# A change to a kernel

A Trainium2 kernel in raw Bass. Each change is traced through the code before it is run; then its result is given, and at the end why.

## The inputs

From the reference program:

~~~python
kernel_name = 'mk_macaron_d1_jaxref_r8_110c62'
~~~

The reference program's inputs, by name, type and shape:

~~~text
L0_attn_hidden_states: float32 [1, 2048, 128]
L0_attn_Wq: float32 [128, 128]
L0_attn_Wk: float32 [128, 128]
L0_attn_Wv: float32 [128, 128]
L0_attn_Wg: float32 [128, 128]
L0_attn_Wo: float32 [128, 128]
L0_attn_sk_w1: float32 [128, 16]
L0_attn_sk_w2: float32 [16, 256]
L0_attn_sk_b2: float32 [256]
L0_attn_sv_w1: float32 [128, 16]
L0_attn_sv_w2: float32 [16, 256]
L0_attn_sv_b2: float32 [256]
L0_attn_gnorm_w: float32 [32]
L0_ffn_shared_gate: float32 [256, 128]
L0_ffn_shared_up: float32 [256, 128]
L0_ffn_shared_down: float32 [128, 256]
L0_ffn_gate_w: float32 [8, 128, 256]
L0_ffn_up_w: float32 [8, 128, 256]
L0_ffn_down_w: float32 [8, 256, 128]
L0_ffn_router_w: float32 [8, 128]
L0_ffn_routing_bias: float32 [8]
~~~

## The kernel

This version passes the check below. Parts that the changes do not touch are left out, as marked.

~~~python
from contextlib import ExitStack
import numpy as np
import concourse.bass as bass
from concourse import mybir
ALU = mybir.AluOpType
ACT = mybir.ActivationFunctionType
F32 = mybir.dt.float32
F16 = mybir.dt.float16
BF16 = mybir.dt.bfloat16
U32 = mybir.dt.uint32
AX_X = mybir.AxisListType.X
P = 128
T = 2048
D = 128
NC = T // P
GT = 4
NG = NC // GT
GW = GT * P
ER = 8
E = ER + 1
I = 256
IH = I // P
EW = 3 * I
H = 4
DK = D // H
M = 64
LOW = 16
HM = H * M
EPS = 1e-5
CLAMP = 32.0
XS = 64.0
WS = 64.0
HS = 16.0
WF = 3
SPF = NG * E
C_ID = 0
# ... lines 37 to 44 stand in the diff
def constants():
    half = DK // 2
    inv = np.float32(1.0) / np.float32(10000.0) ** (np.arange(half, dtype=np.float32) / np.float32(half))
    angle = np.arange(T, dtype=np.float32)[:, None] * inv.astype(np.float32)[None, :]
    row = np.arange(P)
    out = np.zeros((P, C_END), np.float32)
    out[:, C_ID:C_ID + P] = np.eye(P)
# ... lines 52 to 58 stand in the diff
        out[:, at:at + NC * half] = table.reshape(P, NC * half)
    return out
def macaron_kernel(nc, x_in, consts, w_ffn, w_router, router_bias, w_qkvg, w_low, w_slots, w_out, gnorm, out):
    x_d = x_in.rearrange("(g c p) d -> g p c d", p=P, c=GT)
    out_d = out.rearrange("(g c p) d -> g p c d", p=P, c=GT)
    with ExitStack() as ctx:
        def sb(name, shape, dt=F32):
            return ctx.enter_context(nc.sbuf_tensor(name, shape, dt))
        def sem(name):
            return ctx.enter_context(nc.semaphore(name))
        x = sb("x", [P, NC, D])
        cst = sb("cst", [P, C_END])
        wf = sb("wf", [P, WF, EW])
        wsc = sb("wsc", [P, EW])
# ... lines 73 to 79 stand in the diff
        wqkvg = sb("wqkvg", [P, 4 * D])
        wlow = sb("wlow", [P, 2 * LOW])
        wqkvg_hi = sb("wqkvg_hi", [P, 4 * D], F16)
        wqkvg_lo = sb("wqkvg_lo", [P, 4 * D], F16)
        wlow_hi = sb("wlow_hi", [P, 2 * LOW], F16)
        wlow_lo = sb("wlow_lo", [P, 2 * LOW], F16)
        wslots_hi = sb("wslots_hi", [P, 2 * HM], F16)
        wslots_lo = sb("wslots_lo", [P, 2 * HM], F16)
        tri16 = sb("tri16", [P, P], BF16)
        rest16 = sb("rest16", [P, P], BF16)
        head16 = sb("head16", [P, H, P], F16)
        zero16 = sb("zero16", [P, HM + 4 * DK], F16)
        ident16 = sb("ident16", [P, P], F16)
        wslots = sb("wslots", [P, 2 * HM])
# ... lines 94 to 97 left out
        rstd = sb("rstd", [P, NG, GT])
        shift = sb("shift", [P, NG, GT])
        xn = sb("xn", [P, 2, GT, D])
        xt_hi = sb("xt_hi", [P, T], F16)
        xt_lo = sb("xt_lo", [P, T], F16)
        score_z = sb("score_z", [P, NC, ER])
        score = sb("score", [P, NC, ER])
        top = sb("top", [P, NC, 8])
        top_at = sb("top_at", [P, NC, 8], U32)
        top_af = sb("top_af", [P, NC, 2])
        top_sum = sb("top_sum", [P, NC])
        top_inv = sb("top_inv", [P, NC])
        share = sb("share", [P, NC, 2])
        pick = sb("pick", [P, 2, NC, ER])
        wts = sb("wts", [P, NC, E])
# ... lines 113 to 116 left out
        low_hi = sb("low_hi", [P, T], F16)
# ... lines 118 to 156 left out
        var_e = sb("var_e", [P, NC])
        power = sb("power", [P, NC])
        o2 = sb("o2", [P, D])
        o3 = sb("o3", [P, D])
# ... lines 161 to 167 stand in the diff
        qk_t_ps = qk_ps[:, P:3 * P].bitcast(F16)
        logit_ps, o_ps = s_ps[:, 0:HM], c_ps[:, 0:P]
        vslot_t_ps, pz_t_ps = vturn_ps[:, 0:HM], vturn_ps[:, HM:2 * HM]
        o_t_ps, y_ps = oturn_ps[:, 0:P], oturn_ps[:, P:2 * P]
        ident, tri, rest = cst[:, C_ID:C_ID + P], cst[:, C_TRI:C_TRI + P], cst[:, C_REST:C_REST + P]
        x_loaded = [sem(f"x_loaded{g}") for g in range(NG)]
        consts_loaded = sem("consts_loaded")
        router_loaded = sem("router_loaded")
        experts_loaded = [sem(f"expert{e}_loaded") for e in range(E)]
        attn_loaded = sem("attn_loaded")
        out_written = sem("out_written")
        wscaled, whi_done, wlo_done, wr_split = sem("wscaled"), sem("whi_done"), sem("wlo_done"), sem("wr_split")
        var_done, shift_done = sem("var_done"), sem("shift_done")
        stats_done, mv_done, rstd_done, xn_done = sem("stats_done"), sem("mv_done"), sem("rstd_done"), sem("xn_done")
        xt_turned, xt_hi_done, xt_lo_done = sem("xt_turned"), sem("xt_hi_done"), sem("xt_lo_done")
        router_done, z_done, score_done, route_step = sem("router_done"), sem("z_done"), sem("score_done"), sem("route_step")
# ... lines 184 to 190 stand in the diff
                 "s_done vslot_turned vslot_copied sums_done s_mask_done state_copied logits_done sums_ln sums_guess "
                 "sums_prod sums_inv back_done state_zero "
                 "logit_scaled min_done centred prob_done prob_summed pz_done pinv_done pz_turned p_copied "
                 "a_done a_mask_done o_done o1_done sq_done ss_done o_var_done orstd_done o2_done o3_done o_turned o_copied y_done y_added")
        S = {n: sem(n) for n in names.split()}
        block = ctx.enter_context(nc.Block())
        @block.sync
        def _(sp):
            sp.dma_start(x[:, 0:GT, :], x_d[0]).then_inc(x_loaded[0], 16)
            sp.dma_start(cst[:, :], consts).then_inc(consts_loaded, 16)
            sp.dma_start(wr[:, :], w_router).then_inc(router_loaded, 16)
            sp.dma_start(rbias[:, :], router_bias).then_inc(router_loaded, 16)
# ... lines 203 to 210 stand in the diff
                sp.dma_start(out_d[g], x[:, g * GT:(g + 1) * GT, :]).then_inc(out_written, 16)
            sp.wait_ge(out_written, 16 * NG)
        @block.scalar
        def _(act):
# ... lines 215 to 236 stand in the diff
                    u = IH * s + ih
                    if not (f == 0 and first and g == 0):
                        act.wait_ge(hmul_done, u - 1)
                    act.wait_ge(gate_done, u + 1)
                    act.activation(gate_s[:, ih, :], gate_ps[ih][:, :], ACT.Silu,
                                   scale=1.0 / (XS * WS)).then_inc(silu_done, 1)
                    act.wait_ge(hmul_done, u + 1)
# ... lines 244 to 261 stand in the diff
                act.activation(v_all[:, g * GT:(g + 1) * GT, :], v_ps[g % 2][:, :].rearrange("p (c d) -> p c d", d=D), ACT.Copy,
                               scale=1.0 / (XS * WS)).then_inc(S["v_copied"], 1)
                act.wait_ge(S["g_projected"], g + 1)
                act.activation(gate_raw[:, g * GT:(g + 1) * GT, :], g_ps[g % 2][:, :].rearrange("p (c d) -> p c d", d=D), ACT.Silu,
                               scale=1.0 / (XS * WS)).then_inc(S["gate_silu"], 1)
            def front_a(c, p, n):
                act.wait_ge(S["clip_done"], c + 1)
                if n >= 2:
                    act.wait_ge(S["back_done"], c - 1)
                act.activation(slots[:, p, :], clipped[:, p, :], ACT.Exp, scale=1.0 / WS).then_inc(S["slots_exp"], 1)
                act.activation(slot_b1[:, p, :], clipped[:, p, :], ACT.Exp, scale=1.0 / WS).then_inc(S["slots_b1"], 1)
            def front_b(c, p, n):
                act.wait_ge(S["slots_rest"], c + 1)
                act.activation(slot_b2[:, p, :], slot_r[:, :], ACT.Copy).then_inc(S["slots_b2"], 1)
            def front_c(c, p, n):
# ... lines 277 to 279 left out
                act.activation(qk_hi[:, :], qk[:, p, :], ACT.Copy).then_inc(S["qk_hi_done"], 1)
            def front_e(c, p, n):
# ... lines 282 to 285 left out
                act.activation(qk_t[:, p, :, :], qk_t_ps.rearrange("p (a t) -> p a t", a=4), ACT.Copy).then_inc(S["qk_t_copied"], 1)
                act.activation(q_t[:, p, :], q_t_ps, ACT.Copy).then_inc(S["q_t_copied"], 1)
# ... lines 288 to 292 left out
            def mid_e(c, p, n):
                act.wait_ge(S["sums_ln"], c + 1)
                act.activation(slot_i0[:, :], slot_ln[:, :], ACT.Exp, scale=-1.0).then_inc(S["sums_guess"], 1)
# ... lines 296 to 314 left out
            def mid_c(c, p, n):
# ... lines 316 to 318 left out
                act.activation(prob[:, :], logit_c[:, :], ACT.Exp, scale=-DK ** -0.5).then_inc(S["prob_done"], 1)
            def mid_f(c, p, n):
# ... lines 321 to 323 left out
                act.activation(p_t[:, p, :, :], pz_t_ps.rearrange("p (a b) -> p a b", a=2), ACT.Copy, scale=-1.0).then_inc(S["p_copied"], 1)
            def last_a(c, p, n):
# ... lines 326 to 328 left out
                act.activation(o_t[:, :], o_t_ps, ACT.Copy).then_inc(S["o_copied"], 1)
            def attn_step(i, n):
                front, mid, last, end = stages(i, n)
# ... lines 332 to 347 left out
                if mid:
                    mid_c(*mid)
                if front:
# ... lines 351 to 364 stand in the diff
            nc.gpsimd.memset(power[:, :], -0.5).then_inc(power_set, 1)
            nc.gpsimd.memset(low_hi[:, :], 0.0).then_inc(power_set, 1)
            nc.gpsimd.memset(low_lo[:, :], 0.0).then_inc(power_set, 1)
            nc.gpsimd.memset(state[:, :, :], 0.0).then_inc(power_set, 1)
            nc.gpsimd.memset(zero16[:, :], 0.0).then_inc(power_set, 1)
            pool.wait_ge(power_set, 5)
            def root(dst, src, n):
                if n:
                    pool.wait_ge(rstd_done, n)
# ... lines 374 to 400 stand in the diff
                if n >= 1:
                    pool.wait_ge(S["o3_done"], c)
                nc.gpsimd.tensor_tensor(o_rstd[:, :], o_var[:, :], power[:, 0:H], ALU.pow).then_inc(S["orstd_done"], 1)
# ... lines 404 to 417 stand in the diff
                if n >= 1:
                    pool.wait_ge(S["slots_b3"], c)
                nc.gpsimd.tensor_tensor(slot_r[:, :], slots[:, p, :], slot_b1[:, p, :], ALU.subtract).then_inc(S["slots_rest"], 1)
                pool.wait_ge(S["slots_b2"], c + 1)
                nc.gpsimd.tensor_tensor(slot_b3[:, p, :], slot_r[:, :], slot_b2[:, p, :], ALU.subtract).then_inc(S["slots_b3"], 1)
            def o_gated(c, p, n):
                pool.wait_ge(S["o1_done"], c + 1)
                if n >= 1:
                    pool.wait_ge(S["o3_done"], c)
                nc.gpsimd.tensor_tensor(o2[:, :], o1[:, :], gates[:, c, :], ALU.mult).then_inc(S["o2_done"], 1)
            def attn_step(i, n):
                front, mid, last, end = stages(i, n)
                if front:
                    slot_rests(*front)
                if last:
# ... lines 433 to 463 stand in the diff
                dve.wait_ge(stats_done, m + 1)
                for c in range(GT):
                    i = nc.vector.bn_aggr(mv[:, g, c, :], stats[:, g, c, :])
                i.then_inc(mv_done, 1)
            def centre(f, g):
                dve.wait_ge(rstd_done, NG * f + g + 1)
                if f:
                    dve.wait_ge(xn_done, NG * f)
                nc.vector.scalar_tensor_tensor(shift[:, g, :], mv[:, g, :, 0], -1.0, rstd[:, g, :], ALU.mult,
# ... lines 473 to 522 stand in the diff
                for c in range(2 * j, 2 * j + 2):
                    t = g * GT + c
                    i = nc.vector.scalar_tensor_tensor(x[:, t, :], down_ps[j][:, c % 2 * P:(c % 2 + 1) * P],
                                                       wts[:, t, e:e + 1] if isinstance(e, int) else wts[:, t, bass.ds(e, 1)],
                                                       x[:, t, :], ALU.mult, ALU.add)
                i.then_inc(added, 1)
            def hidden(f, u, ih, first):
                dve.wait_ge(silu_done, u + 1)
                dve.wait_ge(up_done, u + 1)
                if not first:
                    dve.wait_ge(hlo_done, u - 1)
                nc.vector.scalar_tensor_tensor(h32[:, ih, :], up_ps[ih][:, :], HS / (XS * WS), gate_s[:, ih, :],
                                               ALU.mult, ALU.mult).then_inc(hmul_done, 1)
            def rest_of(u, g, ih):
# ... lines 537 to 543 stand in the diff
                    if not (e2 is None and g == 0 and ih == 0):
# ... lines 545 to 560 stand in the diff
                                               low_hi[0:2 * LOW, g * GW:(g + 1) * GW], ALU.mult,
                                               ALU.subtract).then_inc(S["low_lo_done"], 1)
            def rope(c, p, n):
                dve.wait_ge(S["projected"], c + 1)
# ... lines 565 to 574 left out
                nc.vector.tensor_tensor(dst[:, :, 1, :], src[:, :, 0, :],
                                        sin.unsqueeze(1).broadcast_to([P, 2 * H, half]), ALU.mult).then_inc(S["rope_parts"], 1)
# ... lines 577 to 582 left out
                nc.vector.tensor_tensor(to[:, :, 1, :], tc_[:, :, 1, :], dst[:, :, 1, :], ALU.add).then_inc(S["qk_done"], 1)
            def qk_rest(c, p, n):
                dve.wait_ge(S["qk_hi_done"], c + 1)
                dve.wait_ge(S["qk_done"], c + 1)
                nc.vector.tensor_tensor(qk_lo[:, :], qk[:, p, :], qk_hi[:, :], ALU.subtract).then_inc(S["qk_lo_done"], 1)
            def clip(c, p, n):
                dve.wait_ge(S["slots_done"], c + 1)
                if n >= 2:
                    dve.wait_ge(S["slots_b1"], c - 1)
                nc.vector.tensor_scalar(clipped[:, p, :], slots_ps[:, :], CLAMP * WS, -CLAMP * WS, ALU.min,
                                        ALU.max).then_inc(S["clip_done"], 1)
# ... lines 594 to 655 left out
            def norm_b(c, p, n):
# ... lines 657 to 660 left out
                nc.vector.scalar_tensor_tensor(o3[:, :].rearrange("p (h d) -> p h d", h=H), o2[:, :].rearrange("p (h d) -> p h d", h=H),
                                               DK ** 0.5, o_rstd[:, :].unsqueeze(2).broadcast_to([P, H, DK]), ALU.mult,
                                               ALU.mult).then_inc(S["o3_done"], 1)
            def add_y(c, p, n):
                dve.wait_ge(S["y_done"], c + 1)
                nc.vector.tensor_tensor(x[:, c, :], y_ps, x[:, c, :], ALU.add).then_inc(S["y_added"], 1)
            def attn_step(i, n):
                front, mid, last, end = stages(i, n)
# ... lines 669 to 686 left out
                if mid:
                    soft_b(*mid)
                if front:
# ... lines 690 to 723 stand in the diff
                    mm(dst, xt_hi[:, ts], wr_lo[:, :], start=False, stop=False)
                    i = mm(dst, xt_lo[:, ts], wr_hi[:, :], start=False, stop=True)
                i.then_inc(router_done, 1)
            def wcols(parts, e, at, n):
                return parts[:, e, at:at + n]
            def down_half(f, e, g, j):
                s = SPF * f + NG * e + g
# ... lines 731 to 736 stand in the diff
                    for ih in range(IH):
                        at = 2 * I + ih * D
                        for hp, wp in ((h_hi, w_hi), (h_hi, w_lo), (h_lo, w_hi)):
                            i = mm(dst, hp[:, g, ih, c * P:(c + 1) * P], wcols(wp, e, at, D),
                                   start=(k == 0), stop=(k == 3 * IH - 1))
                            k += 1
                i.then_inc(down_done, 1)
            def unit(f, e, g, ih, first):
                u = IH * (SPF * f + NG * e + g) + ih
                if not (f == 0 and first):
                    pe.wait_ge(hmul_done, u - 1)
                ts = slice(g * GW, (g + 1) * GW)
                for at, ps, done in ((ih * P, gate_ps[ih], gate_done), (I + ih * P, up_ps[ih], up_done)):
                    mm(ps[:, :], wcols(w_hi, e, at, P), xt_hi[:, ts], start=True, stop=False)
# ... lines 751 to 757 stand in the diff
                        down_half(f, 0, g - 2, 1)
# ... lines 759 to 783 stand in the diff
                three(low_ps[g % 2], (wlow_hi[:, :], wlow_lo[:, :]), (xt_hi[:, ts], xt_lo[:, ts]), S["low_turned"])
                for ps, at, done, read in ((v_ps[g % 2], 2 * D, "v_projected", "v_copied"), (g_ps[g % 2], 3 * D, "g_projected", "gate_silu")):
                    if g >= 2:
                        pe.wait_ge(S[read], g - 1)
                    for c in range(GT):
                        ts = slice((g * GT + c) * P, (g * GT + c + 1) * P)
                        dst, ws = ps[:, c * D:(c + 1) * D], slice(at, at + D)
                        mm(dst, xt_hi[:, ts], wqkvg_hi[:, ws], start=True, stop=False)
                        mm(dst, xt_hi[:, ts], wqkvg_lo[:, ws], start=False, stop=False)
                        i = mm(dst, xt_lo[:, ts], wqkvg_hi[:, ws], start=False, stop=True)
                    i.then_inc(S[done], 1)
            def project(c, p, n):
                if n >= 1:
                    pe.wait_ge(S["q_t_copied"], c)
                else:
                    pe.wait_ge(S["v_copied"], NG)
                three(qk_ps[:, 0:2 * D], (xt_hi[:, bass.ds(c * P, P)], xt_lo[:, bass.ds(c * P, P)]),
                      (wqkvg_hi[:, 0:2 * D], wqkvg_lo[:, 0:2 * D]), S["projected"])
            def slot_logits(c, p, n):
# ... lines 803 to 809 stand in the diff
            def turn_qk(c, p, n):
                pe.wait_ge(S["qk_lo_done"], c + 1)
                nc.tensor.transpose(q_t_ps, qk[:, p, 0:D], ident)
# ... lines 813 to 815 left out
            def scores(c, p, n):
                pe.wait_ge(S["q_spread"], c + 1)
                if n >= 1:
                    pe.wait_ge(S["logit_scaled"], c)
                else:
                    pe.wait_ge(S["gate_silu"], NG)
                three(s_ps[:, :], (qk_t[:, p, 2, :], qk_t[:, p, 3, :]), (q_heads[:, p, 0, :, :], q_heads[:, p, 1, :, :]), S["s_done"])
# ... lines 823 to 885 left out
            def turn_o(c, p, n):
                pe.wait_ge(S["o3_done"], c + 1)
                if n >= 1:
                    pe.wait_ge(S["y_added"], c)
                nc.tensor.transpose(o_t_ps, o3[:, :], ident).then_inc(S["o_turned"], 1)
# ... lines 891 to 893 left out
            def attn_step(i, n):
                front, mid, last, end = stages(i, n)
# ... lines 896 to 915 left out
                if last:
                    outputs(*last)
                if mid:
# ... lines 919 to 948 stand in the diff
    import concourse.bacc as _bacc
    from concourse import mybir as _mybir
    from concourse.bass_utils import run_bass_kernel_spmd as _run
# ... lines 952 to 961 left out
    arrays = {
# ... lines 963 to 971 left out
        "gnorm": _np.broadcast_to(_np.tile(a["attn_gnorm_w"], H), (P, D)),
# ... lines 973 to 980 left out
~~~

## The check

Each version is built for the chip and then run in the instruction-level simulator with its race detector on. The run must end, and the outputs must be finite and agree with the reference within bounds. A version can fail by a data race, a semaphore race, a deadlock, NaN or inf, wrong values, a read of memory that it has not written, or a refusal by the build. The simulator fills memory that was never written with NaN and refuses most reads of bytes that still belong to an earlier tile.

## Change 1, to the kernel above

~~~diff
--- before.py
+++ after.py
@@ -37,8 +37,7 @@
 C_TRI = C_ID + P
 C_REST = C_TRI + P
 C_HEAD = C_REST + P
-C_PAIR = C_HEAD + H
-C_IOTA = C_PAIR + 2
+C_IOTA = C_HEAD + H
 C_COS = C_IOTA + ER
 C_SIN = C_COS + NC * DK // 2
 C_END = C_SIN + NC * DK // 2
@@ -52,7 +51,6 @@
     out[:, C_TRI:C_TRI + P] = row[:, None] <= row[None, :]
     out[:, C_REST:C_REST + P] = row[:, None] > row[None, :]
     out[:, C_HEAD:C_HEAD + H] = row[:, None] // DK == np.arange(H)[None, :]
-    out[:, C_PAIR:C_PAIR + 2] = -1.0 * (row[:, None] // M == np.arange(2)[None, :])
     out[:, C_IOTA:C_IOTA + ER] = np.arange(ER)[None, :]
     for at, f in ((C_COS, np.cos), (C_SIN, np.sin)):
         table = (f(angle).astype(np.float32) / np.float32(XS * WS)).reshape(NC, P, half).transpose(1, 0, 2)
@@ -73,7 +71,6 @@
         w_hi = sb("w_hi", [P, E, EW], F16)
         w_lo = sb("w_lo", [P, E, EW], F16)
         wr = sb("wr", [P, ER])
-        wrs = sb("wrs", [P, ER])
         wr_hi = sb("wr_hi", [P, ER], F16)
         wr_lo = sb("wr_lo", [P, ER], F16)
         rbias = sb("rbias", [P, ER])
@@ -161,7 +158,8 @@
         o_t = sb("o_t", [P, P])
         bank = [ctx.enter_context(nc.psum_tensor(f"bank{b}", [P, 512], F32)) for b in range(8)]
         gate_ps, up_ps, down_ps = [bank[0], bank[1]], [bank[2], bank[3]], [bank[4], bank[5]]
-        xt_ps, router_ps = [bank[6], bank[7]], bank[7][:, 0:NC * ER]
+        xt_ps = [bank[6:8], bank[6:8], bank[2:4]]
+        router_ps = bank[5][:, 0:NC * ER]
         low_ps, v_ps, g_ps = [b[0:2 * LOW, :] for b in bank[0:2]], bank[2:4], bank[4:6]
         state_ps, sum_ps, qk_ps, slots_ps, s_ps, c_ps, vturn_ps, oturn_ps = bank
         q_t_ps = qk_ps[:, 0:P]
@@ -184,7 +182,7 @@
         gate_done, up_done, silu_done, hmul_done = sem("gate_done"), sem("up_done"), sem("silu_done"), sem("hmul_done")
         hhi_done, hlo_done, down_done, added = sem("hhi_done"), sem("hlo_done"), sem("down_done"), sem("added")
         ones_set, shared_set, power_set = sem("ones_set"), sem("shared_set"), sem("power_set")
-        attn_split, consts_cast = sem("attn_split"), sem("consts_cast")
+        whi0_done, wr_hi_done, wlo0_done = sem("whi0_done"), sem("wr_hi_done"), sem("wlo0_done")
         names = ("low_turned low_hi_done low_lo_done v_projected v_copied g_projected gate_silu gate_ready "
                  "projected slots_done clip_done slots_exp slots_b1 slots_rest slots_b2 slots_b3 rope_parts qk_done "
                  "qk_hi_done qk_lo_done qk_turned qk_t_copied q_t_copied q_spread a_even "
@@ -203,8 +201,10 @@
             for g in range(1, NG):
                 sp.dma_start(x[:, g * GT:(g + 1) * GT, :], x_d[g]).then_inc(x_loaded[g], 16)
             for e in range(1, E):
-                if e >= WF:
-                    sp.wait_ge(wscaled, e - WF + 2)
+                if e == WF:
+                    sp.wait_ge(wlo0_done, 1)
+                elif e > WF:
+                    sp.wait_ge(wscaled, e - WF)
                 sp.dma_start(wf[:, e % WF, :], w_ffn[e]).then_inc(experts_loaded[e], 16)
             for g in range(NG):
                 sp.wait_ge(added, 2 * (SPF + SPF - NG + g + 1))
@@ -215,22 +215,28 @@
             act.dma_start(wf[:, 0, :], w_ffn[0]).then_inc(experts_loaded[0], 16)
             for dst, src in ((wqkvg, w_qkvg), (wlow, w_low), (wslots, w_slots), (wo, w_out), (gn, gnorm)):
                 act.dma_start(dst[:, :], src).then_inc(attn_loaded, 16)
-            def tokens(f):
-                for g in range(NG):
-                    act.wait_ge(shift_done, NG * f + g + 1)
-                    if NG * f + g >= 2:
-                        act.wait_ge(xt_turned, NG * f + g - 1)
-                    for c in range(GT):
-                        i = act.activation(xn[:, g % 2, c, :], x[:, g * GT + c, :], ACT.Identity,
-                                           bias=shift[:, g, c:c + 1], scale=rstd[:, g, c:c + 1])
-                    i.then_inc(xn_done, 1)
-                    act.wait_ge(xt_turned, NG * f + g + 1)
-                    if f == 1 and g == 0:
-                        act.wait_ge(up_done, IH * SPF)
-                    if f == 2 and g == 0:
-                        act.wait_ge(S["slots_done"], NC)
-                    act.activation(xt_hi[:, g * GW:(g + 1) * GW], xt_ps[g % 2][:, :], ACT.Copy,
-                                   scale=XS).then_inc(xt_hi_done, 1)
+            def split_first():
+                act.wait_ge(router_loaded, 32)
+                act.activation(wr_hi[:, :], wr[:, :], ACT.Copy, scale=WS).then_inc(wr_hi_done, 1)
+                act.wait_ge(experts_loaded[0], 16)
+                act.activation(w_hi[:, 0, :], wf[:, 0, :], ACT.Copy, scale=WS).then_inc(whi0_done, 1)
+            def apply(k, g):
+                act.wait_ge(shift_done, NG * k + g + 1)
+                if NG * k + g >= 2:
+                    act.wait_ge(xt_turned, NG * k + g - 1)
+                for c in range(GT):
+                    i = act.activation(xn[:, g % 2, c, :], x[:, g * GT + c, :], ACT.Identity,
+                                       bias=shift[:, g, c:c + 1], scale=rstd[:, g, c:c + 1])
+                i.then_inc(xn_done, 1)
+            def high(k, g):
+                act.wait_ge(xt_turned, NG * k + g + 1)
+                if k == 1:
+                    act.wait_ge(up_done, IH * (NG * (E - 1) + g + 1))
+                if k == 2 and g == 0:
+                    act.wait_ge(S["slots_done"], NC)
+                    act.wait_ge(S["projected"], NC)
+                act.activation(xt_hi[:, g * GW:(g + 1) * GW], xt_ps[k][g % 2][:, :], ACT.Copy,
+                               scale=XS).then_inc(xt_hi_done, 1)
             def step(f, e, g, first):
                 s = SPF * f + NG * e + g
                 for ih in range(IH):
@@ -244,18 +250,23 @@
                     if not (f == 0 and first):
                         act.wait_ge(down_done, 2 * (s - NG) + 2)
                     act.activation(h_hi[:, g, ih, :], h32[:, ih, :], ACT.Copy).then_inc(hhi_done, 1)
-            def ffn(f):
+            def scores(f):
                 act.wait_ge(z_done, f + 1)
                 act.activation(score[:, :, :], score_z[:, :, :], ACT.Sigmoid).then_inc(score_done, 1)
+                act.preload_act_table(ACT.Silu)
+            def ffn(f):
                 for g in range(NG):
                     step(f, 0, g, True)
-                with act.Fori(1, E) as e:
+                with act.Fori(1, E - 1 if f == 0 else E) as e:
                     for g in range(NG):
                         step(f, e, g, False)
+                if f == 0:
+                    for g in range(NG):
+                        step(f, E - 1, g, False)
             def prepare(g):
                 act.wait_ge(S["low_turned"], g + 1)
                 if g == 0:
-                    act.wait_ge(ones_set, 3)
+                    act.wait_ge(ones_set, 2)
                 act.activation(low_hi[0:2 * LOW, g * GW:(g + 1) * GW], low_ps[g % 2], ACT.Copy,
                                scale=1.0 / (XS * WS)).then_inc(S["low_hi_done"], 1)
                 act.wait_ge(S["v_projected"], g + 1)
@@ -351,14 +362,44 @@
                     front_e(*front)
                 if mid:
                     mid_f(*mid)
-            tokens(0)
+            def before(i):
+                if i == NC + 1:
+                    act.preload_act_table(ACT.Sigmoid)
+                    apply(2, 0)
+                    apply(2, 1)
+                if i == NC + 2:
+                    high(2, 0)
+                    apply(2, 2)
+                    high(2, 1)
+            act.preload_act_table(ACT.Sigmoid)
+            split_first()
+            apply(0, 0)
+            apply(0, 1)
+            high(0, 0)
+            apply(0, 2)
+            high(0, 1)
+            apply(0, 3)
+            high(0, 2)
+            high(0, 3)
+            scores(0)
             ffn(0)
-            tokens(1)
-            for g in range(NG):
+            apply(1, 0)
+            apply(1, 1)
+            high(1, 0)
+            apply(1, 2)
+            high(1, 1)
+            apply(1, 3)
+            high(1, 2)
+            prepare(0)
+            high(1, 3)
+            for g in range(1, NG):
                 prepare(g)
             act.preload_act_table_set("natural_log_exp_and_others")
-            attention(act, attn_step)
-            tokens(2)
+            attention(act, attn_step, before)
+            apply(2, 3)
+            high(2, 2)
+            high(2, 3)
+            scores(1)
             ffn(1)
         @block.gpsimd
         def _(pool):
@@ -374,27 +415,21 @@
                 nc.gpsimd.tensor_scalar(var_e[:, 0:dst.shape[1]], src, EPS, None, ALU.add).then_inc(var_done, 1)
                 pool.wait_ge(var_done, n + 1)
                 nc.gpsimd.tensor_tensor(dst, var_e[:, 0:dst.shape[1]], power[:, 0:dst.shape[1]], ALU.pow).then_inc(rstd_done, 1)
-            def tokens(f):
-                for g in range(NG):
+            def tokens(f, first, end):
+                for g in range(first, end):
                     pool.wait_ge(mv_done, NG * f + g + 1)
                     if f and g == 0:
                         pool.wait_ge(xn_done, NG * f)
                     root(rstd[:, g, :], mv[:, g, :, 1], NG * f + g)
-            tokens(0)
-            pool.wait_ge(router_loaded, 32)
-            nc.gpsimd.tensor_scalar(wrs[:, :], wr[:, :], WS, None, ALU.mult).then_inc(wscaled, 1)
-            pool.wait_ge(wscaled, 1)
-            nc.gpsimd.tensor_copy(wr_hi[:, :], wrs[:, :]).then_inc(whi_done, 1)
-            pool.wait_ge(whi_done, 1)
-            nc.gpsimd.tensor_tensor(wr_lo[:, :], wrs[:, :], wr_hi[:, :], ALU.subtract).then_inc(wr_split, 1)
-            for e in range(E):
+            tokens(0, 0, NG)
+            for e in range(1, E):
                 pool.wait_ge(experts_loaded[e], 16)
-                if e:
-                    pool.wait_ge(wlo_done, e)
+                if e > 1:
+                    pool.wait_ge(wlo_done, e - 1)
                 nc.gpsimd.tensor_scalar(wsc[:, :], wf[:, e % WF, :], WS, None, ALU.mult).then_inc(wscaled, 1)
-                pool.wait_ge(wscaled, e + 2)
+                pool.wait_ge(wscaled, e)
                 nc.gpsimd.tensor_copy(w_hi[:, e, :], wsc[:, :]).then_inc(whi_done, 1)
-                pool.wait_ge(whi_done, e + 2)
+                pool.wait_ge(whi_done, e)
                 nc.gpsimd.tensor_tensor(w_lo[:, e, :], wsc[:, :], w_hi[:, e, :], ALU.subtract).then_inc(wlo_done, 1)
             def o_root(c, p, n):
                 pool.wait_ge(S["o_var_done"], c + 1)
@@ -404,14 +439,22 @@
             def split(hi, lo, src, scaled, n):
                 pool.wait_ge(wlo_done, n)
                 nc.gpsimd.tensor_scalar(scaled, src, WS, None, ALU.mult).then_inc(wscaled, 1)
-                pool.wait_ge(wscaled, n + 2)
+                pool.wait_ge(wscaled, n + 1)
                 nc.gpsimd.tensor_copy(hi, scaled).then_inc(whi_done, 1)
-                pool.wait_ge(whi_done, n + 2)
+                pool.wait_ge(whi_done, n + 1)
                 nc.gpsimd.tensor_tensor(lo, scaled, hi, ALU.subtract).then_inc(wlo_done, 1)
             pool.wait_ge(attn_loaded, 80)
-            split(wlow_hi[:, :], wlow_lo[:, :], wlow[:, :], wsc[:, 0:2 * LOW], E)
-            split(wqkvg_hi[:, :], wqkvg_lo[:, :], wqkvg[:, :], wsc[:, 0:4 * D], E + 1)
-            split(wslots_hi[:, :], wslots_lo[:, :], wslots[:, :], wsc[:, 0:2 * HM], E + 2)
+            split(wlow_hi[:, :], wlow_lo[:, :], wlow[:, :], wsc[:, 0:2 * LOW], E - 1)
+            split(wqkvg_hi[:, :], wqkvg_lo[:, :], wqkvg[:, :], wsc[:, 0:4 * D], E)
+            split(wslots_hi[:, :], wslots_lo[:, :], wslots[:, :], wsc[:, 0:2 * HM], E + 1)
+            pool.wait_ge(consts_loaded, 16)
+            nc.gpsimd.tensor_copy(tri16[:, :], tri)
+            nc.gpsimd.tensor_copy(rest16[:, :], rest)
+            nc.gpsimd.tensor_copy(ident16[:, :], ident)
+            nc.gpsimd.tensor_copy(head16[:, :, :], cst[:, C_HEAD:C_HEAD + H].unsqueeze(2).broadcast_to([P, H, P])).then_inc(ones_set, 1)
+            pool.wait_ge(ones_set, 1)
+            nc.gpsimd.memset(low_hi[2 * LOW:2 * LOW + 1, :], 1.0).then_inc(ones_set, 1)
+            pool.wait_ge(ones_set, 2)
             def slot_rests(c, p, n):
                 pool.wait_ge(S["slots_b1"], c + 1)
                 pool.wait_ge(S["slots_exp"], c + 1)
@@ -433,31 +476,34 @@
                     o_gated(*last)
                 if last:
                     o_root(*last)
-            tokens(1)
+            def before(i):
+                if i == NC:
+                    tokens(2, 0, NG - 1)
+            tokens(1, 0, NG)
             for g in range(NG):
                 pool.wait_ge(S["gate_silu"], g + 1)
                 for c in range(g * GT, (g + 1) * GT):
                     i = nc.gpsimd.tensor_tensor(gates[:, c, :], gate_raw[:, c, :], gn[:, :], ALU.mult)
                 i.then_inc(S["gate_ready"], 1)
             pool.wait_ge(S["gate_ready"], NG)
-            attention(pool, attn_step)
-            tokens(2)
+            attention(pool, attn_step, before)
+            tokens(2, NG - 1, NG)
         @block.vector
         def _(dve):
             nc.vector.memset(wts[:, :, 0:1], 0.5 / (WS * HS)).then_inc(shared_set, 1)
-            dve.wait_ge(consts_loaded, 16)
-            nc.vector.tensor_copy(tri16[:, :], tri).then_inc(ones_set, 1)
-            nc.vector.tensor_copy(rest16[:, :], rest)
-            nc.vector.tensor_copy(ident16[:, :], ident)
-            nc.vector.tensor_copy(head16[:, :, :], cst[:, C_HEAD:C_HEAD + H].unsqueeze(2).broadcast_to([P, H, P])).then_inc(ones_set, 1)
-            dve.wait_ge(power_set, 5)
-            nc.vector.memset(low_hi[2 * LOW:2 * LOW + 1, :], 1.0).then_inc(ones_set, 1)
+            def split_first():
+                dve.wait_ge(wr_hi_done, 1)
+                nc.vector.scalar_tensor_tensor(wr_lo[:, :], wr[:, :], WS, wr_hi[:, :], ALU.mult, ALU.subtract).then_inc(wr_split, 1)
+                dve.wait_ge(whi0_done, 1)
+                nc.vector.scalar_tensor_tensor(w_lo[:, 0, :], wf[:, 0, :], WS, w_hi[:, 0, :], ALU.mult, ALU.subtract).then_inc(wlo0_done, 1)
             def moments(f, g):
                 m = NG * f + g
                 if f == 0:
                     dve.wait_ge(x_loaded[g], 16)
-                elif g == 0:
-                    dve.wait_ge(*((added, 2 * SPF) if f == 1 else (S["y_added"], NC)))
+                elif f == 1:
+                    dve.wait_ge(added, 2 * (NG * (E - 1) + g + 1))
+                else:
+                    dve.wait_ge(S["y_added"], GT * (g + 1))
                 for c in range(GT):
                     i = nc.vector.bn_stats(stats[:, g, c, :], x[:, g * GT + c, :])
                 i.then_inc(stats_done, 1)
@@ -473,50 +519,54 @@
                                                ALU.mult).then_inc(shift_done, 1)
             def low_part(f, g):
                 dve.wait_ge(xt_hi_done, NG * f + g + 1)
-                nc.vector.scalar_tensor_tensor(xt_lo[:, g * GW:(g + 1) * GW], xt_ps[g % 2][:, :], XS,
+                nc.vector.scalar_tensor_tensor(xt_lo[:, g * GW:(g + 1) * GW], xt_ps[f][g % 2][:, :], XS,
                                                xt_hi[:, g * GW:(g + 1) * GW], ALU.mult,
                                                ALU.subtract).then_inc(xt_lo_done, 1)
-            def tokens(f):
-                moments(f, 0)
-                for g in range(NG):
-                    if g + 1 < NG:
-                        moments(f, g + 1)
-                    centre(f, g)
-                    if g:
-                        low_part(f, g - 1)
-                low_part(f, NG - 1)
-            routed = [0]
-            def chain(ins):
-                routed[0] += 1
-                ins.then_inc(route_step, 1)
-                dve.wait_ge(route_step, routed[0])
-            def route(f):
-                dve.wait_ge(router_done, f + 1)
+            def route_z(f):
+                dve.wait_ge(router_done, NG * (f + 1))
                 dve.wait_ge(router_loaded, 32)
                 nc.vector.scalar_tensor_tensor(score_z[:, :, :], router_ps.rearrange("p (c e) -> p c e", e=ER),
                                                1.0 / (XS * WS), rbias[:, :].unsqueeze(1).broadcast_to([P, NC, ER]), ALU.mult,
                                                ALU.add).then_inc(z_done, 1)
+            def routed(f, n):
+                dve.wait_ge(route_step, 8 * f + n)
+            def route_best(f):
                 dve.wait_ge(score_done, f + 1)
                 for c in range(NC):
                     i = nc.vector.max(top[:, c, :], score[:, c, :])
-                chain(i)
+                i.then_inc(route_step, 1)
+            def route_which(f):
+                routed(f, 1)
                 for c in range(NC):
                     i = nc.vector.max_index(top_at[:, c, :], top[:, c, :], score[:, c, :])
-                chain(i)
+                i.then_inc(route_step, 1)
+            def route_sum(f):
+                routed(f, 2)
                 nc.vector.tensor_copy(top_af[:, :, :], top_at[:, :, 0:2])
-                chain(nc.vector.tensor_tensor(top_sum[:, :], top[:, :, 0], top[:, :, 1], ALU.add))
-                chain(nc.vector.reciprocal(top_inv[:, :], top_sum[:, :]))
-                chain(nc.vector.scalar_tensor_tensor(share[:, :, :], top[:, :, 0:2], 0.5 / (WS * HS),
-                                                     top_inv[:, :].unsqueeze(2).broadcast_to([P, NC, 2]), ALU.mult, ALU.mult))
+                nc.vector.tensor_tensor(top_sum[:, :], top[:, :, 0], top[:, :, 1], ALU.add).then_inc(route_step, 1)
+            def route_inverse(f):
+                routed(f, 3)
+                nc.vector.reciprocal(top_inv[:, :], top_sum[:, :]).then_inc(route_step, 1)
+            def route_share(f):
+                routed(f, 4)
+                nc.vector.scalar_tensor_tensor(share[:, :, :], top[:, :, 0:2], 0.5 / (WS * HS),
+                                               top_inv[:, :].unsqueeze(2).broadcast_to([P, NC, 2]), ALU.mult,
+                                               ALU.mult).then_inc(route_step, 1)
+            def route_pick(f):
+                routed(f, 5)
                 for k in range(2):
                     i = nc.vector.tensor_tensor(pick[:, k, :, :], cst[:, C_IOTA:C_IOTA + ER].unsqueeze(1).broadcast_to([P, NC, ER]),
                                                 top_af[:, :, k:k + 1].broadcast_to([P, NC, ER]), ALU.is_equal)
-                chain(i)
+                i.then_inc(route_step, 1)
+            def route_weigh(f):
+                routed(f, 6)
                 for k in range(2):
                     i = nc.vector.tensor_tensor(pick[:, k, :, :], pick[:, k, :, :],
                                                 share[:, :, k:k + 1].broadcast_to([P, NC, ER]), ALU.mult)
-                chain(i)
-                chain(nc.vector.tensor_tensor(wts[:, :, 1:E], pick[:, 0, :, :], pick[:, 1, :, :], ALU.add))
+                i.then_inc(route_step, 1)
+            def route_weights(f):
+                routed(f, 7)
+                nc.vector.tensor_tensor(wts[:, :, 1:E], pick[:, 0, :, :], pick[:, 1, :, :], ALU.add).then_inc(route_step, 1)
             def add_half(f, e, g, j):
                 s = SPF * f + NG * e + g
                 dve.wait_ge(down_done, 2 * s + j + 1)
@@ -537,7 +587,7 @@
                 dve.wait_ge(hhi_done, u + 1)
                 nc.vector.tensor_tensor(h_lo[:, g, ih, :], h32[:, ih, :], h_hi[:, g, ih, :],
                                         ALU.subtract).then_inc(hlo_done, 1)
-            def step(f, e, g, e2):
+            def step(f, e, g, e2, extras=(None, None)):
                 for ih in range(IH):
                     u = IH * (SPF * f + NG * e + g) + ih
                     hidden(f, u, ih, f == 0 and e2 is None and g == 0)
@@ -545,16 +595,32 @@
                         rest_of(u - 1, (g - (ih == 0)) % NG, 1 - ih)
                     if not (e2 is None and g < 2):
                         add_half(f, e if g >= 2 else e2, (g - 2) % NG, ih)
+                    if extras[ih]:
+                        extras[ih](f)
             def ffn(f):
-                for g in range(NG):
-                    step(f, 0, g, None)
-                with dve.Fori(1, E) as e:
+                step(f, 0, 0, None, (route_best, None))
+                step(f, 0, 1, None, (route_which, route_sum))
+                step(f, 0, 2, None, (route_inverse, route_share))
+                step(f, 0, 3, None, (route_pick, route_weigh))
+                route_weights(f)
+                routed(f, 8)
+                with dve.Fori(1, E - 1 if f == 0 else E) as e:
                     for g in range(NG):
                         step(f, e, g, e - 1)
+                if f == 0:
+                    for g in range(NG):
+                        step(f, E - 1, g, E - 2)
+                        if g == 2:
+                            moments(1, 0)
+                    centre(1, 0)
+                    moments(1, 1)
                 rest_of(IH * SPF * (f + 1) - 1, NG - 1, 1)
                 for g in (NG - 2, NG - 1):
                     for j in range(2):
                         add_half(f, E - 1, g, j)
+                    if f == 0:
+                        moments(1, g)
+                        centre(1, g - 1)
             def prepare(g):
                 dve.wait_ge(S["low_hi_done"], g + 1)
                 nc.vector.scalar_tensor_tensor(low_lo[0:2 * LOW, g * GW:(g + 1) * GW], low_ps[g % 2], 1.0 / (XS * WS),
@@ -690,34 +756,66 @@
                     spread_q(*front)
                 if last:
                     norm_a(*last)
-            tokens(0)
-            route(0)
+            def before(i):
+                if i == NC:
+                    for g in range(NG - 1):
+                        moments(2, g)
+                if i == NC + 1:
+                    for g in range(NG - 1):
+                        centre(2, g)
+                if i == NC + 2:
+                    low_part(2, 0)
+                    low_part(2, 1)
+            moments(0, 0)
+            moments(0, 1)
+            centre(0, 0)
+            moments(0, 2)
+            centre(0, 1)
+            split_first()
+            moments(0, 3)
+            centre(0, 2)
+            low_part(0, 0)
+            centre(0, 3)
+            low_part(0, 1)
+            low_part(0, 2)
+            low_part(0, 3)
+            route_z(0)
             ffn(0)
-            tokens(1)
-            for g in range(NG):
+            low_part(1, 0)
+            centre(1, 3)
+            low_part(1, 1)
+            low_part(1, 2)
+            prepare(0)
+            low_part(1, 3)
+            for g in range(1, NG):
                 prepare(g)
-            attention(dve, attn_step)
-            tokens(2)
-            route(1)
+            attention(dve, attn_step, before)
+            moments(2, 3)
+            centre(2, 3)
+            low_part(2, 2)
+            low_part(2, 3)
+            route_z(1)
             ffn(1)
         @block.tensor
         def _(pe):
             mm = nc.tensor.matmul
-            def tokens(f):
-                for g in range(NG):
-                    n = NG * f + g
-                    pe.wait_ge(xn_done, n + 1)
-                    if f == 2 and g == 0:
-                        pe.wait_ge(S["y_added"], NC)
-                    if g >= 2:
-                        pe.wait_ge(xt_lo_done, n - 1)
-                    for c in range(GT):
-                        i = nc.tensor.transpose(xt_ps[g % 2][:, c * P:(c + 1) * P], xn[:, g % 2, c, :], ident)
-                    i.then_inc(xt_turned, 1)
-            def router(f):
+            def turn(k, g):
+                n = NG * k + g
+                pe.wait_ge(xn_done, n + 1)
+                if k == 2 and g == 0:
+                    pe.wait_ge(S["q_t_copied"], NC)
+                    pe.wait_ge(S["clip_done"], NC)
+                elif g >= 2:
+                    pe.wait_ge(xt_lo_done, n - 1)
+                for c in range(GT):
+                    i = nc.tensor.transpose(xt_ps[k][g % 2][:, c * P:(c + 1) * P], xn[:, g % 2, c, :], ident)
+                i.then_inc(xt_turned, 1)
+            def router(f, g):
                 pe.wait_ge(wr_split, 1)
-                pe.wait_ge(xt_lo_done, NG * (2 * f + 1))
-                for c in range(NC):
+                if f and g == 0:
+                    pe.wait_ge(S["o1_done"], NC)
+                pe.wait_ge(xt_lo_done, NG * 2 * f + g + 1)
+                for c in range(g * GT, (g + 1) * GT):
                     ts = slice(c * P, (c + 1) * P)
                     dst = router_ps[:, c * ER:(c + 1) * ER]
                     mm(dst, xt_hi[:, ts], wr_hi[:, :], start=True, stop=False)
@@ -731,6 +829,8 @@
                 pe.wait_ge(hlo_done, 2 * s + 2)
                 if not (f == 0 and isinstance(e, int) and e == 0 and g == 0):
                     pe.wait_ge(added, 2 * (s - 1) + j + 1)
+                if isinstance(e, int) and e == 0 and g == 0 and j == 1:
+                    pe.wait_ge(z_done, f + 1)
                 for c in range(2 * j, 2 * j + 2):
                     dst = down_ps[j][:, c % 2 * P:(c % 2 + 1) * P]
                     k = 0
@@ -751,7 +851,9 @@
                     mm(ps[:, :], wcols(w_lo, e, at, P), xt_hi[:, ts], start=False, stop=False)
                     mm(ps[:, :], wcols(w_hi, e, at, P), xt_lo[:, ts], start=False, stop=True).then_inc(done, 1)
             def ffn(f):
-                pe.wait_ge(wlo_done, 1)
+                pe.wait_ge(wlo0_done, 1)
+                if f:
+                    pe.wait_ge(S["y_added"], NC)
                 for g in range(NG):
                     unit(f, 0, g, 0, g == 0)
                     if g >= 2:
@@ -759,25 +861,31 @@
                     unit(f, 0, g, 1, g == 0)
                     if g >= 1:
                         down_half(f, 0, g - 1, 0)
-                with pe.Fori(1, E) as e:
+                with pe.Fori(1, E - 1 if f == 0 else E) as e:
                     if f == 0:
-                        pe.wait_ge(wlo_done, e + 1)
-                    for g in range(NG):
-                        unit(f, e, g, 0, False)
-                        down_half(f, e if g >= 2 else e - 1, (g - 2) % NG, 1)
-                        unit(f, e, g, 1, False)
-                        down_half(f, e if g >= 1 else e - 1, (g - 1) % NG, 0)
+                        pe.wait_ge(wlo_done, e)
+                    step(f, e, e - 1)
+                if f == 0:
+                    pe.wait_ge(wlo_done, E - 1)
+                    step(f, E - 1, E - 2)
                 down_half(f, E - 1, NG - 2, 1)
                 for j in range(2):
                     down_half(f, E - 1, NG - 1, j)
+            def step(f, e, before):
+                for g in range(NG):
+                    unit(f, e, g, 0, False)
+                    down_half(f, e if g >= 2 else before, (g - 2) % NG, 1)
+                    unit(f, e, g, 1, False)
+                    down_half(f, e if g >= 1 else before, (g - 1) % NG, 0)
             def three(dst, a, b, signal):
                 mm(dst, a[0], b[0], start=True, stop=False)
                 mm(dst, a[0], b[1], start=False, stop=False)
                 mm(dst, a[1], b[0], start=False, stop=True).then_inc(signal, 1)
             def prepare(g):
                 ts = slice(g * GW, (g + 1) * GW)
+                pe.wait_ge(xt_lo_done, NG + g + 1)
                 if g == 0:
-                    pe.wait_ge(wlo_done, E + 2)
+                    pe.wait_ge(wlo_done, E + 1)
                     pe.wait_ge(added, 2 * SPF)
                 if g >= 2:
                     pe.wait_ge(S["low_lo_done"], g - 1)
@@ -803,7 +911,7 @@
                 if n >= 1:
                     pe.wait_ge(S["clip_done"], c)
                 else:
-                    pe.wait_ge(wlo_done, E + 3)
+                    pe.wait_ge(wlo_done, E + 2)
                     pe.wait_ge(S["low_lo_done"], NG)
                 three(slots_ps[:, :], (low_hi[:, bass.ds(c * P, P)], low_lo[:, bass.ds(c * P, P)]),
                       (wslots_hi[:, :], wslots_lo[:, :]), S["slots_done"])
@@ -919,30 +1027,47 @@
                     add_state(*mid)
                 if mid:
                     turn_p(*mid)
+            def before(i):
+                if i == NC + 2:
+                    turn(2, 0)
+                    turn(2, 1)
             pe.wait_ge(consts_loaded, 16)
-            tokens(0)
-            router(0)
+            turn(0, 0)
+            turn(0, 1)
+            router(0, 0)
+            turn(0, 2)
+            router(0, 1)
+            turn(0, 3)
+            router(0, 2)
+            router(0, 3)
             ffn(0)
-            tokens(1)
-            pe.wait_ge(xt_lo_done, 2 * NG)
-            for g in range(NG):
+            for g in range(NG - 1):
+                turn(1, g)
+            prepare(0)
+            turn(1, 3)
+            for g in range(1, NG):
                 prepare(g)
             pe.wait_ge(S["low_lo_done"], NG)
             mm(state_ps[:, 0:HM + 4 * DK], zero16[:, 0:P], zero16[:, :], start=True, stop=True, skip_group_check=True)
-            attention(pe, attn_step)
-            tokens(2)
-            router(1)
+            attention(pe, attn_step, before)
+            turn(2, 2)
+            router(1, 0)
+            router(1, 1)
+            turn(2, 3)
+            router(1, 2)
+            router(1, 3)
             ffn(1)
 def stages(i, n):
     return [(i - late, (n - late) % 2, n - late) if 0 <= n - late < NC else None
             for late in range(4)]
-def attention(eng, step):
+def attention(eng, step, before):
     for i in range(4):
         step(i, i)
     with eng.Fori(2, NC // 2) as k:
         step(2 * k, 4)
         step(2 * k + 1, 5)
     for i in range(NC, NC + 3):
+        before(i)
         step(i, i)
 def kernel(**inputs):
     import numpy as _np
~~~

### Trace

1. Hunks in order.
- Constants: `C_PAIR` goes, `C_IOTA` moves down by 2; `wrs` goes.
- PSUM: `xt_ps` becomes three pairs (banks 6/7, 6/7, 2/3); `router_ps` moves from bank 7 to bank 5.
- Semaphores: `whi0_done`, `wr_hi_done`, `wlo0_done` in; `attn_split`, `consts_cast` out.
- SP: ring waits for `wf`.
- ACT: `split_first`, `apply`, `high`, peeled last expert, table preloads, `before(i)`.
- Pool: experts 1..8 only, renumbered splits, casts of `tri16`, `rest16`, `ident16`, `head16`, the ones row of `low_hi`; `tokens(2,0,3)` inside attention.
- DVE: `split_first`, routing in eight pieces, early `moments`/`centre`, peeled expert.
- PE: `turn`, `router(f,g)`, peeled `step`, new waits, two turns inside attention.

2. Weights. Expert 0 is split by ACT (`whi0_done`) then DVE (`wlo0_done`). Pool for e=1 raises `wscaled`, `whi_done`, `wlo_done` to 1, at e=8 to 8. `split` with n=8,9,10 waits for 9,10,11 on scaled/high and ends `wlo_done` at 9 (wlow), 10 (wqkvg), 11 (wslots). PE `prepare` waits E+1=10, `slot_logits` E+2=11, loop e waits e, the peeled expert waits 8. All match.
SP ring: e=3 overwrites slot 0 after `wlo0_done` 1, which follows both readers. e=4 waits `wscaled` 1, the read of expert 1; e=8 waits 5, the read of expert 5 in slot 2. Correct.

3. Removed DVE waits. Does DVE read `cst` before it is loaded? `route_pick` reads C_IOTA. PE has `pe.wait_ge(consts_loaded, 16)` before `turn(0,0)`; `xt_turned`, then `xt_hi_done`, lead to DVE `low_part(0,0)`, earlier in DVE's order. Closed. The 16-bit constants: Pool casts follow `consts_loaded`; each Q7 core runs its instructions in its own order, so head16's completion on all cores covers the earlier three. The memset of row 32 follows `ones_set` 1 and the older zero memset follows `power_set` 5. ACT `prepare(0)` waits `ones_set` 2 before it writes `low_hi[0:32]`; `low_hi_done` carries this to DVE and `low_lo_done` to PE ahead of attention. The `low_lo` zero fill rides on the same chain.

4. First token pass. DVE: moments 0,1, centre 0, moments 2, centre 1, split, moments 3, centre 2, low 0, centre 3, low 1..3. ACT: split, apply 0,1, high 0, apply 2, high 1, apply 3, high 2,3. DVE's split needs `whi0_done`, which ACT gives before any apply. low 0 needs high 0, which needs turn 0 and apply 0: shift 1 is already there. apply 3 needs shift 4 after low 0, available. PE turn 2 needs `xt_lo_done` 1, router(0,1) needs 2, turn 3 needs 2 and `xn_done` 4. No cycle. `xn` reuse: apply 2 waits `xt_turned` 1. Bank 6 is reused only after DVE's read, the later of its two reads.

5. Router in bank 5, which is also `down_ps[1]`. `router_done` gets four per pass; `route_z` waits 4, then 8. Each group of three matmuls closes before the next `start=True`, so bank-wide clearing of written bits (the Trainium skill's PSUM page) harms no open group. The first down write to bank 5 is `down_half(f,0,0,1)`, with `pe.wait_ge(z_done, f + 1)`, after the DVE read. Bank 4 is not involved.

6. Routing. Increments per pass: best 1, which 2, sum 3, inverse 4, share 5, pick 6, weigh 7, weights 8. Waits `8*f+n`, n=1..7 then 8, agree; in pass 1 the first wait is 9. The Trainium skill's VectorE page warns that same-engine read-after-write needs a semaphore: `top_af` has no increment of its own, but the later `top_sum` increment to 3 and the wait for 5 in `route_pick` cover it. Are `wts[...,1:E]` read early? Expert 0 reads column 0; expert 1 is first used after `routed(f, 8)`. Good.

7. Tail of ffn(0). `moments(1,0)` waits added 2*(32+1)=66. In the peeled step, g=2 adds both halves of group 0, bringing `added` to 66. g=3 brings 68, the wait of `moments(1,1)`. The closing adds give 70 and 72, matching groups 2 and 3. `centre(1,0)` waits `rstd_done` 5; Pool's path there (experts, splits, casts) needs neither PE's tail nor DVE's tail, only `mv_done` 5 and `xn_done` 4. `centre(1,1)` waits 6, moments already issued. No cycle.
Overwriting `xt_hi` group g waits `up_done` 2*(32+g+1): 66 for g=0, 72 for g=3, exactly the last matmul reading that group.

8. Second pass. PE: turns 0,1,2, prepare 0, turn 3, prepare 1..3. ACT: apply 0,1, high 0, apply 2, high 1, apply 3, high 2, prepare 0, high 3. Turn 2 needs `xt_lo_done` 5: DVE low 0 follows high 0. Prepare 0 needs 5, added 72 and wlo 10. DVE low 2 needs high 2, which needs turn 2; DVE prepare 0 follows ACT prepare 0; low 3 follows high 3. PE turn 3 needs 6 and `xn_done` 8. Prepare 3 waits `xt_lo_done` 8, so banks 6/7 are drained before attention uses them. Banks 0..5 are free at added 72.

9. Attention overlap. NC=16. After step 15 `y_added` is 13; `moments(2,2)` at i=16 waits 12. Pool then gives `rstd_done` 9..11, with `xn_done` 8 met. DVE centres at i=17, ACT apply 0,1 at i=17, writing `xn` after `xt_turned` 7 and 8. Step 17 has no front or mid, so the Sigmoid preload precedes no visible Exp of the front or mid stage.
PE turns into banks 2/3 at i=18. Can a reader remain? PE waits `q_t_copied` 16 and `clip_done` 16; rope's reads precede the qk turn. `xn_done` 9 also follows ACT and DVE step 16, where front has ended. `high(2,0)` waits `slots_done` and `projected` 16 before overwriting `xt_hi`; `low_part(2,0)` follows `xt_hi_done` 9. Order of ACT high 0, apply 2 (`xt_turned` 9), high 1 is satisfiable.

10. After attention. turn(2,2) needs `xt_lo_done` 9, `xn_done` 11. router(1,0) waits `o1_done` 16 before bank 5. ACT apply 3 waits shift 12, from `moments(2,3)` (added y 16) and Pool's last root. high 2, low 2, router(1,2) at 11, router(1,3) at 12. ffn(1) then writes banks 2/3 only after all four low parts. Banks 0/1 follow `y_added` 16.

11. Left-out lines could still name `C_PAIR` or the removed semaphores, or read another column of bank 5; none is printed, and these cannot be judged. `preload_act_table` is a different name from the `preload_act_table_set` shown; its existence is likewise not shown. Space: `wrs` shrinks SBUF.

12. Weighing: no count, bank or order fault found. The riskiest new access is `turn(2,0)` into bank 2 during attention, closed by `pe.wait_ge(S["q_t_copied"], NC)` with `clip_done` for bank 3. The forecast is that the version passes.

Verdict before the run: it passes the check (chance of passing: 86 in 100).

### Result

The version passed the check.

## Why change 1 passed

A near version failed with a data race:

~~~text
RaceCondition: Serialization hazard (Pool instruction with Q7 core 0 writing SBUF partitions 32-47 then Pool instruction with Q7 core 2 writing SBUF partitions 32-47): the earlier instruction is Pool instruction #56 and engine Pool is only synchronized with Pool instructions through #55 when the current instruction issues; two Q7 cores both reading, or both writing, the same 16 SBUF partitions at the same time can corrupt data and hang the Pool engine (seen on trn2 hardware). Make the Pool engine wait for the earlier instruction's completion before it issues the current one.
Earlier instruction:
[cut]
~~~

From that version to this one:

~~~diff
--- before.py
+++ after.py
@@ -455,4 +455,5 @@
             pool.wait_ge(ones_set, 1)
             nc.gpsimd.memset(low_hi[2 * LOW:2 * LOW + 1, :], 1.0).then_inc(ones_set, 1)
+            pool.wait_ge(ones_set, 2)
             def slot_rests(c, p, n):
                 pool.wait_ge(S["slots_b1"], c + 1)
~~~

The change moves the ones-row memset from DVE to Pool: `nc.gpsimd.memset(low_hi[2 * LOW:2 * LOW + 1, :], 1.0)`. Its operand starts at partition 32, and Q7 cores are counted from the operand's start, so core 0 writes there. In operands starting at partition 0, core 2 serves partitions 32-47. Pool program order does not order different cores (the GPSIMD skill page), so each switch needs a completion wait.

Two waits close it. `pool.wait_ge(ones_set, 1)` stands between the `head16` copy (core 2) and the memset (core 0). `pool.wait_ge(ones_set, 2)` stands between the memset and later Pool work.

The near version lacks only the second, and its message names exactly that direction: core 0 writing partitions 32-47, then core 2 writing them. The earlier instruction is likely this memset. The later one is likely the `var_e` write in `root` for `tokens(1, 0, NG)`. The message as printed names neither. The waits in front of `root` (`mv_done`, `xn_done`) do not depend on the memset. The different destination buffers do not help, since the message's rule concerns partitions.

The passing kernel before the change wrote this row with `nc.vector.memset`, so no Pool core pair arose.

On a chip. No chip run of this version is shown, and a pass in the simulator leaves that open.

The trace in hindsight. The forecast was right, but no step decided the real risk. Step 3 closed the order into the memset by "`ones_set` 1" and the readers by `ones_set` 2. It did not ask what follows the memset on Pool or count cores from start partition 32.

Step 3 is false in "the older zero memset follows `power_set` 5": the zero memset of `low_hi` is one of the five increments, and `pool.wait_ge(power_set, 5)` comes after it.

Step 9's "`y_added` is 13" and its placement of rope rest on left-out step bodies.

The pass settles, for the checker, step 11's doubts about the removed names and `preload_act_table`.

To carry over. When an instruction with a nonzero start partition moves to Pool, count its Q7 cores from that start and check for a completion wait both before it and after it, against neighbouring Pool instructions on the same 16 partitions, even in other buffers.
